# A change to a kernel

A Trainium2 kernel in raw Bass. Each change is traced through the code before it is run; then its result is given, and at the end why.

## The inputs

From the reference program:

~~~python
kernel_name = 'mk_cond_seq_d1_seqx_r2_440f1b'
~~~

The reference program's inputs, by name, type and shape:

~~~text
x: float32 [8, 512, 576]
cond_1152: float32 [8, 576]
L0_cond_qkv_w: float32 [576, 1728]
L0_cond_qkv_b: float32 [1728]
L0_cond_out_w: float32 [576, 576]
L0_cond_out_b: float32 [576]
L0_cond_w1: float32 [576, 2304]
L0_cond_b1: float32 [2304]
L0_cond_w2: float32 [2304, 576]
L0_cond_b2: float32 [576]
L0_cond_ada_w: float32 [576, 3456]
L0_cond_ada_b: float32 [3456]
~~~

## The kernel

This version passes the check below. Parts that the changes do not touch are left out, as marked.

~~~python
import concourse.bass as bass
from concourse import mybir
F32 = mybir.dt.float32
F32R = mybir.dt.float32r
ACT = mybir.ActivationFunctionType
ALU = mybir.AluOpType
AX_X = mybir.AxisListType.X
B, T, D = 8, 512, 576
H, HD = 16, 36
E = 4 * D
P = 128
EPS = 1e-6
NT = T // P
NK = 5
TAIL = D - 4 * P
DP = NK * P
NQ = 4
HQ = H // NQ
NC = 2 * D // P
QW = HQ * HD
UN = 2 * H
VW = 2 * HD + 1
MW = HD + 2
HALF = D // 2
NJ = E // P
YA = 256
YB = D - YA
T_BANK = (1, 0, 1, 0, 0)
SCALE = float(HD) ** -0.5
# ... lines 30 to 38 stand in the diff
    def __init__(self, nc, base):
        self.nc, self.at = nc, base
    def tile(self, name, shape, dtype=F32):
        n = 4
        for s in shape[1:]:
            n *= s
        t = self.nc.alloc_sbuf_tensor_at(name, shape, dtype, offset=self.at)
        self.at += (n + 31) // 32 * 32
        return t
def f32(ap):
# ... lines 49 to 73 stand in the diff
def bank_of(job):
    kind = job[0]
    if kind == "T":
# ... lines 77 to 85 stand in the diff
N_SCORE = HQ * NT
class Uses:
    def __init__(self, first, jobs, b=0):
        self.first, self.jobs, self.b = first, jobs, b
    def full(self, job):
        return self.first + self.jobs.index(job) + 1
# ... lines 92 to 94 left out
def body_uses(b, has_next):
    return Uses(b * N_BODY + len(PROLOGUE), in_order(JOBS[has_next]), b)
def conditioned_block(nc, x, cond_t, wqk, bqk, wv, bv, wo, bo, w1, b1, w2, b2, ada_w, ada_b, out):
    base = (nc.sbuf_base + 63) // 64 * 64
    lay = Layout(nc, base)
    sem = nc.alloc_semaphore
# ... lines 101 to 106 stand in the diff
    rstd = lay.tile("rstd", [P, NT])
    eps_half = lay.tile("eps_half", [P, 2, NT])
# ... lines 109 to 122 left out
    wo_lo = lay.tile("wo_lo", [P, NK - 1, D], F32R)
    y_hi = lay.tile("y_hi", [P, NK, T], F32R)
# ... lines 125 to 135 stand in the diff
    pv_at = lay.at
    pv_lo = lay.tile("pv_lo", [VW, 2, T], F32R)
    pv_end = lay.at
    lay.at = pv_at
    pv_f = lay.tile("pv_f", [VW, 2, T])
# ... lines 141 to 144 left out
    v_sb = lay.tile("v_sb", [P, NT, H, VW], F32R)
# ... lines 146 to 149 left out
    lay.at = e_at
    e_f = lay.tile("e_f", [P, 2, 2 * T])
    lay.at = e_at
    at_hi = lay.tile("at_hi", [P, 2, NK, P], F32R)
    at_lo = lay.tile("at_lo", [P, 2, NK, P], F32R)
    lay.at = shared
    raw = [lay.tile(f"raw{i}", [P, NK, D]) for i in range(4)]
    cond_sb = lay.tile("cond_sb", [P, NK, B])
    cond_e = lay.tile("cond_e", [P, NK, B])
# ... lines 159 to 164 stand in the diff
    w1_lo = lay.tile("w1_lo", [P, NK - 1, E], F32R)
    w2_hi = lay.tile("w2_hi", [P, NJ, D], F32R)
# ... lines 167 to 180 left out
    lay.at = raw_at
    raw2 = [lay.tile(f"raw2_{i}", [P, RAW]) for i in range(3)]
    assert lay.at <= b_end <= nc.sbuf_usable_end, b_end
    mm = [nc.alloc_psum_tensor(f"mm{i}", [P, 512], F32) for i in range(2)]
    pv = [nc.alloc_psum_tensor(f"pv{i}", [P, 512], F32) for i in range(2)]
    sct = nc.alloc_psum_tensor("sct", [P, 2, 512], F32)
# ... lines 187 to 192 stand in the diff
    s_raw = sem("s_raw")
    s_rawk = [sem(f"s_rawk{i}") for i in range(4)]
    s_cond = sem("s_cond")
# ... lines 196 to 201 stand in the diff
    xn_in = sem("xn_in")
    xr_in = sem("xr_in")
    modt_in = sem("modt_in")
    m2_in = sem("m2_in")
# ... lines 206 to 211 left out
    ytmp_done = sem("ytmp_done")
    yhi_done = sem("yhi_done")
    y_done = sem("y_done")
# ... lines 215 to 221 stand in the diff
    scs_full = sem("scs_full")
    scs_free = sem("scs_free")
    neg_hi = sem("neg_hi")
    neg_done = sem("neg_done")
# ... lines 226 to 231 left out
    pv_out = sem("pv_out")
    pvhi_done = sem("pvhi_done")
# ... lines 234 to 239 stand in the diff
    r_add = sem("r_add")
    x1_out = sem("x1_out")
    sp_steps = sem("sp_steps")
    a_over = sem("a_over")
    sems_b = {n: sem("b_" + n) for n in (
        "small w_hi w_lo mm_full xn_in xr_in modt_in m5_in chain var_done rstd_done c5_done"
        " scaled xhat_done ztmp_done zhi_done z_done g_done hhi_done h_done m2_done yo_done"
        " o_add out").split()}
    def gather_mod(eng, section, b, done):
        src = mods[section:section + 2, b, :]
        for n in range(2):
            eng.dma_start(modt[:, n, 0:4], src[n, 0:4 * P].rearrange("(k p) -> p k", p=P)).then_inc(done, 16)
        tail = src[:, 4 * P:D].rearrange("s (p o) -> p s o", o=1)
        eng.dma_start(modt[0:TAIL, :, 4:5], tail).then_inc(done, 16)
        eng.dma_start(modt[TAIL:P, :, 4:5], tail).then_inc(done, 16)
# ... lines 255 to 263 left out
    def _(sp):
        def write_chunk(b, c):
            sp.wait_ge(p_done, b * NC + c + 1)
            sp.dma_start(qk_scr[b, :, c * P:(c + 1) * P, :].rearrange("h p t -> p h t"),
                         f32(dense[:, c % 2, :, :])).then_inc(dense_out[c % 2], 16)
        def load_stack(b, q, units=None):
            for c in CHUNKS[q] if q == 0 else (CHUNKS[q][0] - 1,) + CHUNKS[q]:
                sp.wait_ge(dense_out[c % 2], slot_writes(b, c) + 16)
                sp.sem_inc(sp_steps, 1)
            if units is not None:
                sp.wait_ge(sct_full, units)
            par = q % 2
            for dst, first, parts in ((qs[par], 0, (0, 1, 0)), (ks[par], QW, (0, 0, 1))):
                at = 2 * QW * q + first
                for n, part in enumerate(parts):
                    sp.dma_start(f32(dst[n * HD:(n + 1) * HD, :, :]),
                                 qk_scr[b, part, at:at + QW, :].rearrange("(i r) t -> r i t", r=HD)
                                 ).then_inc(stack_in[par], 16)
        def load_neg(count, q):
            sp.wait_ge(neg_done, count)
# ... lines 284 to 290 stand in the diff
            sp.sem_inc(s, 16)
        sp.sem_inc(x1_out, 16)
        load_rows(sp, cond_sb, cond_t, s_small)
# ... lines 294 to 303 stand in the diff
            sp.wait_ge(s_mod_row, 2 * s + 2)
            sp.dma_start(mods[s], mod_row[:, s % 2, :]).then_inc(s_mod_out[s % 2], 16)
            if s + 2 < 6:
                load_rows(sp, raw[s % 2], ada_w[:, (s + 2) * D:(s + 3) * D], s_ada[s % 2])
            if s == 1:
                for i in range(2):
                    sp.wait_ge(s_mod_out[i], 16)
                gather_mod(sp, 0, 0, modt_in)
        for i, w in enumerate((wv, wo)):
            sp.wait_ge(s_w_hi, i + 1)
            sp.wait_ge(s_w_lo, 2 * i + 2)
# ... lines 315 to 354 stand in the diff
        with sp.Fori(0, B - 1) as b:
            body(b, True)
        body(B - 1, False)
        sp.wait_ge(x1_out, 64 * B + 16)
# ... lines 359 to 361 left out
        for n in range(10):
# ... lines 363 to 365 left out
            slot, done = raw2[n % 3], s_rawk[n % 3]
# ... lines 367 to 401 left out
    def _(pool):
# ... lines 403 to 417 left out
        pool.affine_select(out=merge_f[:, 0:HD], in_=merge_f[:, 0:HD], compare_op=ALU.not_equal, fill=1.0,
                           base=0, pattern=[[-1, HD]], channel_multiplier=1).then_inc(s_const, 1)
        pool.wait_ge(s_const, 8)
        pool.affine_select(out=merge_f[:, :], in_=merge_f[:, :], compare_op=ALU.not_equal, fill=1.0,
                           base=-HD, pattern=[[-1, MW]], channel_multiplier=1).then_inc(s_const, 1)
        inverse_deviation(1, var_done, rstd_done)
        pool.wait_ge(s_w_hi, 4)
        pool.wait_ge(s_w_lo, 8)
# ... lines 426 to 431 stand in the diff
        pool.wait_ge(s_const, 12)
        pool.memset(f32(v_sb[:, :, :, VW - 1:VW]), 1.0).then_inc(s_const, 1)
        pool.sem_inc(r_add, 1)
        def body(b, has_next):
            for h in range(H):
# ... lines 437 to 443 stand in the diff
                    pool.tensor_tensor(c2_sb[:, :], c2_sb[:, :], m2_sb[:, :], ALU.mult).then_inc(c2_done, 1)
                    pool.wait_ge(c2_done, b * (NT + 1) + 1)
                    pool.wait_ge(xr_in, b * 64 + 64)
                if H // 2 + 2 <= h < H // 2 + 2 + NT:
                    t = h - H // 2 - 2
                    pool.tensor_tensor(xt[:, t, 0:D], xt[:, t, 0:D], c2_sb[:, :], ALU.add).then_inc(c2_done, 1)
            for t in range(NT):
# ... lines 451 to 453 left out
                pool.tensor_tensor(xt[:, t, 0:D], xt[:, t, 0:D], resid_tmp[:, :], ALU.add).then_inc(r_add, 1)
# ... lines 455 to 461 left out
        def body_b(b, has_next):
# ... lines 463 to 465 left out
            pool.wait_ge(s["xr_in"], b * 64 + 64)
            for t in range(NT):
                pool.tensor_tensor(xr[:, t, :], xr[:, t, :], c5_sb[:, :], ALU.add).then_inc(s["c5_done"], 1)
# ... lines 469 to 474 left out
    def _(act):
        def chunk_hi(b, c, uses):
            act.wait_ge(mm_full, uses.full(("P", c)))
# ... lines 478 to 488 stand in the diff
                act.wait_ge(modt_in, b * 64 + 64)
            else:
                act.wait_ge(y_done, b * NK + k)
            act.activation(y_tmp[:, :], mm[bank_of(("T", k))][:, :], ACT.Identity,
# ... lines 493 to 499 stand in the diff
            act.activation(dst[:, :, col:col + D], raw[2 + n % 2][:, :, :], ACT.Copy).then_inc(s_w_hi, 1)
        act.wait_ge(s_const, 9)
        act.activation(merge[:, :], merge_f[:, :], ACT.Copy).then_inc(s_const, 1)
# ... lines 503 to 512 stand in the diff
        act.sem_inc(pv_out, 2)
        def head_out(b, h, uses):
            act.wait_ge(pv_done, b * UN + 2 * h + 4)
            if h >= 2:
                act.wait_ge(mm_full, uses.full(("O", h - 2)))
            act.activation(pv_f[:, h % 2, :], pv[h % 2][0:VW, :], ACT.Copy).then_inc(pv_out, 1)
            act.activation(pv_hi[:, h % 2, :], pv[h % 2][0:VW, :], ACT.Copy).then_inc(pvhi_done, 1)
        def body(b, has_next):
            uses = body_uses(b, has_next)
            for unit in range(UN):
                n = b * UN + unit
                act.wait_ge(sct_full, n + 2)
                act.wait_ge(pv_done, n + 1)
                act.activation(e_f[:, unit % 2, :].rearrange("p (k t) -> p k t", k=2), sct[:, :, :],
                               ACT.Exp, scale=SCALE).then_inc(sct_free, 1)
                act.wait_ge(sct_free, n + 2)
# ... lines 529 to 537 stand in the diff
                        q = job[1]
                        act.wait_ge(mm_full, uses.full(job))
                        before = (q - 1) % NQ
                        act.wait_ge(rows_in[before % 2], b * 64 + 32 * (before // 2) + 32)
# ... lines 542 to 559 stand in the diff
        body(B - 1, False)
        act.wait_ge(at_hi_done, 2 * NT * B)
        act.sem_inc(a_over, 1)
        s = sems_b
        for n in range(10):
            act.wait_ge(s_rawk[n % 3], 48 + 16 * (n // 3 + 1) + (16 if n % 3 == 1 and n >= 4 else 0))
# ... lines 566 to 604 left out
    def _(dve):
# ... lines 606 to 613 left out
        def normalise(b, tile, rs, sc, done, t):
            if t == 0:
                dve.wait_ge(rs, b * 2 + 2)
            dve.tensor_scalar(tile[:, t, 0:D], tile[:, t, 0:D], moments[:, t, 0:1], rstd[:, t:t + 1],
                              ALU.subtract, ALU.mult).then_inc(sc, 1)
            dve.wait_ge(sc, b * NT + t + 1)
            dve.tensor_copy(tile[:, t, D:DP], tile[:, t, 4 * P:D]).then_inc(done, 1)
        def y_low(b, k, hi_sem, hi_t, lo_t, tmp, done):
            dve.wait_ge(hi_sem, b * NK + k + 1)
            dve.tensor_tensor(lo_t[:, k, :], tmp[:, :], f32(hi_t[:, k, :]), ALU.subtract).then_inc(done, 1)
        def chunk_low(b, c, uses):
            dve.wait_ge(p_hi, b * NC + c + 1)
# ... lines 626 to 643 stand in the diff
            dve.tensor_reduce(rowmax[:, t, q * HQ + i:q * HQ + i + 1], scs[:, tile % 2, :], AX_X, ALU.max
                              ).then_inc(scs_free, 1)
        def neg_low(count, q, uses):
            bank = bank_of(("M", q))
            dve.wait_ge(neg_hi, count)
            dve.tensor_tensor(negmax[:, 1, :], mm[bank][0:HQ, :], f32(negmax[:, 0, :]), ALU.subtract
                              ).then_inc(neg_done, 1)
# ... lines 651 to 654 left out
        dve.tensor_scalar(cond_e[:, :, :], cond_e[:, :, :], 1.0, None, ALU.add).then_inc(s_cond, 1)
# ... lines 656 to 661 left out
        def mod_half(s, half):
# ... lines 663 to 666 left out
            cols = slice(half * HALF, (half + 1) * HALF)
# ... lines 668 to 670 left out
        def weights_low(n):
            dst, hi, col = ((wqk_lo, wqk_hi, 0), (wqk_lo, wqk_hi, D), (wv_lo, wv_hi, 0), (wo_lo, wo_hi, 0))[n]
# ... lines 673 to 676 left out
            dve.tensor_tensor(hi[TAIL:P, 4, col:col + D], r[TAIL:P, 4, :], f32(hi[TAIL:P, 4, col:col + D]),
                              ALU.subtract).then_inc(s_w_lo, 1)
# ... lines 679 to 683 left out
        pro = Uses(0, PROLOGUE)
# ... lines 685 to 688 left out
        weights_low(3)
# ... lines 690 to 701 stand in the diff
        def norm(b, h, uses):
            bank = bank_of(("O", h))
            dve.wait_ge(mm_full, uses.full(("O", h)))
            src = mm[bank][:, 0:NT * 64].rearrange("p (t c) -> p t c", c=64)
            dve.reciprocal(rden[:, h % 4, :, :], src[:, :, HD:HD + 1]).then_inc(rden_done, 1)
            dve.wait_ge(rden_done, b * H + h + 1)
            dve.tensor_tensor(attn[:, :, h * HD:(h + 1) * HD], src[:, :, 0:HD],
                              rden[:, h % 4, :, :].to_broadcast([P, NT, HD]), ALU.mult).then_inc(o_done, 1)
        def body(b, has_next):
            uses = body_uses(b, has_next)
            for unit in range(UN):
# ... lines 713 to 715 left out
                sn = (b * NQ + q + 1) * N_SCORE
                for tile in tiles[:2]:
                    max_of(sn + tile, (q + 1) % NQ, tile)
                dve.wait_ge(ehi_done, n + 1)
                dve.tensor_tensor(e_lo[:, unit % 2, :], e_f[:, unit % 2, :], f32(e_hi[:, unit % 2, :]),
# ... lines 721 to 729 stand in the diff
                    max_of(sn + tile, (q + 1) % NQ, tile)
                for job in JOBS[has_next][unit]:
                    if job[0] == "M":
                        neg_low(b * NQ + q + 2, job[1], uses)
# ... lines 734 to 757 stand in the diff
                    bank = bank_of(("Y", t, half))
                    cols = slice(half * HALF, (half + 1) * HALF)
                    dve.wait_ge(mm_full, uses.full(("Y", t, half)))
                    if half == 0:
                        dve.wait_ge(r_add, b * NT + t + 1)
                    if t == 0 and half == 0:
                        dve.wait_ge(m2_in, b * 32 + 32)
                    dve.tensor_tensor(resid_tmp[:, cols], mm[bank][:, 0:HALF], m2_sb[:, cols], ALU.mult
                                      ).then_inc(yb_done, 1)
            transposed_low(0)
            for t in range(NT):
                if t + 1 < NT:
                    transposed_low(t + 1)
                times_m2(t)
        with dve.Fori(0, B - 1) as b:
            body(b, True)
        body(B - 1, False)
        dve.wait_ge(yb_done, 2 * NT * B + 1)
# ... lines 776 to 779 left out
        for n in range(10):
            dve.wait_ge(s["w_hi"], n + 1)
            r = raw2[n % 3]
            if n < 4:
                dve.tensor_tensor(w1_lo[:, n, :], r[:, :], f32(w1_hi[:, n, :]), ALU.subtract).then_inc(s["w_lo"], 1)
# ... lines 785 to 842 left out
    def _(pe):
        def bank_free(uses, job):
            b, last = uses.b, uses.before(job)
            if last is None:
                if uses.jobs is not PROLOGUE:
# ... lines 848 to 866 stand in the diff
            for k in chunks:
                if before is not None:
                    before(k)
                terms = [(w_hi, y_h), (w_hi, y_l)] + ([(w_lo, y_h)] if k < NK - 1 else [])
                for n, (w, y) in enumerate(terms):
                    last = pe.matmul(acc, w(k), y(k), start=(k == 0 and n == 0), stop=(k == NK - 1 and n == 1))
            return last
        def project(b, c, uses, part=None):
            job = ("P", c)
            if part != 1:
                bank_free(uses, job)
                if c == 0:
                    pe.wait_ge(y_done, b * NK + NK)
            cols = slice(c * P, (c + 1) * P)
            last = split_product(mm[bank_of(job)][:, :], lambda k: wqk_hi[:, k, cols],
                                 lambda k: wqk_lo[:, k, cols], lambda k: y_hi[:, k, :],
                                 lambda k: y_lo[:, k, :], (range(NK), range(2), range(2, NK))[
                                     0 if part is None else part + 1])
            if part != 0:
                last.then_inc(mm_full, 1)
        def project_v(half, t, uses):
            job = ("V", half, t)
            bank = bank_of(job)
            bank_free(uses, job)
            cols = slice(half * HALF, (half + 1) * HALF)
            toks = slice(t * P, (t + 1) * P)
            acc = mm[bank][:, 0:HALF]
            n = 0
            for k in range(NK - 1):
                for lhs, rhs in ((y_hi, wv_hi), (y_hi, wv_lo), (y_lo, wv_hi)):
                    pe.matmul(acc, lhs[:, k, toks], rhs[:, k, cols], start=(n == 0), stop=False)
                    n += 1
            pe.matmul(acc, y_hi[:, 4, toks], wv_hi[:, 4, cols], start=False, stop=False)
            pe.matmul(acc, y_lo[:, 4, toks], wv_hi[:, 4, cols], start=False, stop=True).then_inc(mm_full, 1)
        def transpose_y(k, uses):
            job = ("T", k)
            bank = bank_of(job)
            bank_free(uses, job)
            for t in range(NT):
                last = pe.transpose(mm[bank][:, t * P:(t + 1) * P], xt[:, t, k * P:(k + 1) * P], ident[:, :])
# ... lines 907 to 913 left out
        def maxima(q, uses):
            job = ("M", q)
            bank = bank_of(job)
            bank_free(uses, job)
            for t in range(NT):
                last = pe.matmul(mm[bank][0:HQ, t * P:(t + 1) * P], rowmax[:, t, q * HQ:(q + 1) * HQ],
# ... lines 920 to 922 left out
        for s in range(6):
            pe.wait_ge(s_ada[s % 2], 48 * (s // 2 + 1))
            for half in range(2):
                if s >= 1:
                    pe.wait_ge(s_mod_row, 2 * s - 1 + half)
                for k in range(NK):
                    rows = P if k < NK - 1 else TAIL
                    last = pe.matmul(scs[0:B, half, 0:HALF], cond_s[0:rows, k, :],
                                     raw[s % 2][0:rows, k, half * HALF:(half + 1) * HALF],
                                     start=(k == 0), stop=(k == NK - 1))
                last.then_inc(s_mod_full, 1)
        pro = Uses(0, PROLOGUE)
        pe.wait_ge(s_const, 7)
        pe.wait_ge(xhat_done, NT)
# ... lines 937 to 947 stand in the diff
            scores(n, 0, n)
        pe.wait_ge(scs_free, N_SCORE)
        maxima(0, pro)
        pe.sem_inc(sct_full, 1)
# ... lines 952 to 958 stand in the diff
            pe.wait_ge(elo_done, b * UN + unit + 1)
            if pair == 0:
                pe.wait_ge(pv_out, b * H + h + 1)
            for kk in range(2):
                for part, e in enumerate((e_hi, e_lo)):
                    last = pe.matmul(pv[h % 2][0:VW, :], v_sb[:, 2 * pair + kk, h, :],
# ... lines 965 to 967 left out
            last.then_inc(pv_done, 1)
        def merge_head(b, h, uses):
            job = ("O", h)
            pe.wait_ge(pvlo_done, b * H + h + 1)
            bank_free(uses, job)
            for t in range(NT):
                for n, part in enumerate((pv_hi, pv_lo)):
                    last = pe.matmul(mm[bank_of(job)][:, 64 * t:64 * t + MW], part[:, h % 2, t * P:(t + 1) * P],
                                     merge[:, :], start=(n == 0), stop=(n == 1))
            last.then_inc(mm_full, 1)
        def body(b, has_next):
            uses = body_uses(b, has_next)
            for unit in range(UN):
# ... lines 981 to 991 left out
                for kk in range(2):
                    kt = 2 * (unit % 2) + kk
                    last = pe.matmul(sct[:, kk, :], ks[par][:, h % HQ, kt * P:(kt + 1) * P],
                                     qs[par][:, h % HQ, :], start=True, stop=True)
                last.then_inc(sct_full, 1)
                nq = (q + 1) % NQ
                tiles = SCORE_TILES.get(u, ()) if q < 3 or has_next else ()
                sn = (b * NQ + q + 1) * N_SCORE
                if tiles and tiles[0] == 0:
                    nb = b if q < 3 else b + 1
                    pe.wait_ge(stack_in[nq % 2], nb * 192 + 96 * (nq // 2) + 96)
                for tile in tiles[:1]:
# ... lines 1004 to 1010 stand in the diff
                        if job[1] == 0:
                            pe.wait_ge(xhat_done, b * NT + 2 * NT)
# ... lines 1013 to 1019 stand in the diff
                    product(b, unit - 1)
                for tile in tiles[2:]:
                    scores(sn + tile, nq, tile)
                for job in JOBS[has_next][unit]:
                    if job[0] == "M":
                        pe.wait_ge(scs_free, sn + N_SCORE)
                        maxima(job[1], uses)
# ... lines 1027 to 1044 stand in the diff
                    job = ("Y", t, half)
                    bank = bank_of(job)
                    bank_free(uses, job)
                    cols = slice(half * HALF, (half + 1) * HALF)
                    acc = mm[bank][:, 0:HALF]
                    n = 0
                    for k in range(NK - 1):
                        for lhs, rhs in ((at_hi, wo_hi), (at_hi, wo_lo), (at_lo, wo_hi)):
                            pe.matmul(acc, lhs[:, t % 2, k, :], rhs[:, k, cols], start=(n == 0), stop=False)
                            n += 1
                    pe.matmul(acc, at_hi[:, t % 2, 4, :], wo_hi[:, 4, cols], start=False, stop=False)
                    pe.matmul(acc, at_lo[:, t % 2, 4, :], wo_hi[:, 4, cols], start=False, stop=True
# ... lines 1057 to 1066 stand in the diff
        pe.wait_ge(mm_full, len(PROLOGUE) + N_BODY * (B - 1) + len(in_order(JOBS[False])))
        pe.sem_inc(a_over, 1)
        s = sems_b
        pe.wait_ge(s["w_lo"], 10)
        def transpose_b(b, k):
            bank = T_BANK[k]
# ... lines 1073 to 1078 left out
            for t in range(NT):
                last = pe.transpose(mm[bank][:, t * P:(t + 1) * P], xn[:, t, k * P:(k + 1) * P], ident[:, :])
            last.then_inc(s["mm_full"], 1)
        def up(b, j):
            bank = (j + 1) % 2
# ... lines 1084 to 1087 left out
            cols = slice(j * P, (j + 1) * P)
# ... lines 1089 to 1092 left out
        def down(b, j):
# ... lines 1094 to 1096 left out
            for t in range(NT):
                toks = slice(t * P, (t + 1) * P)
                pair = y_pair[t // 2][:, YA * (t % 2):YA * (t % 2) + YA]
                for n, (lhs, rhs) in enumerate(((h_hi, w2_hi), (h_hi, w2_lo), (h_lo, w2_hi))):
# ... lines 1101 to 1103 left out
                    last = pe.matmul(y_own[t][:, 0:YB], lhs[:, j % 2, toks], rhs[:, j, YA:D],
# ... lines 1105 to 1129 left out
def kernel(**inputs):
# ... lines 1131 to 1146 left out
    for name, v in laid.items():
        v = _np.ascontiguousarray(v)
        arrays[f"in_{name}"] = v
        args.append(nc.dram_tensor(f"in_{name}", v.shape, _mybir.dt.from_np(v.dtype), kind="ExternalInput").ap())
    args.append(nc.dram_tensor("out_x", (B, T, D), F32, kind="ExternalOutput").ap())
# ... lines 1152 to 1154 left out
~~~

## The check

Each version is built for the chip and then run in the instruction-level simulator with its race detector on. The run must end, and the outputs must be finite and agree with the reference within bounds. A version can fail by a data race, a semaphore race, a deadlock, NaN or inf, wrong values, a read of memory that it has not written, or a refusal by the build. The simulator fills memory that was never written with NaN and refuses most reads of bytes that still belong to an earlier tile.

## Change 1, to the kernel above

~~~diff
--- before.py
+++ after.py
@@ -30,9 +30,14 @@
 RAW = E
 CHUNKS = {0: (0, 1, 2), 1: (3, 4), 2: (5, 6), 3: (7, 8)}
 def v_count(uses, half, t):
+    place = half * NT + t
     if uses.jobs is PROLOGUE:
-        return t
-    return uses.b * 2 * NT + NT + (1 - half) * NT + t
+        return place
+    return uses.b * 2 * NT + place + (0 if place >= NT + 2 else 2 * NT)
+def p_batch(uses, c):
+    if uses.jobs is PROLOGUE:
+        return 0
+    return uses.b if c == NC - 1 else uses.b + 1
 def slot_writes(b, c):
     return b * 16 * (5 - c % 2) + 16 * (c // 2) + 16
 class Layout:
@@ -49,25 +54,22 @@
     return ap.bitcast(F32)
 def unit_jobs(has_next):
     jobs = {unit: [] for unit in range(UN)}
-    jobs[1], jobs[3] = [("P", 5)], [("P", 6)]
-    for t in range(NT):
-        jobs[4 + t] = [("V", 1, t)]
-    jobs[9], jobs[11] = [("P", 7)], [("P", 8)]
+    jobs[2], jobs[3], jobs[4] = [("P", NC - 1)], [("V", 1, 2)], [("V", 1, 3)]
     if has_next:
-        jobs[13], jobs[14], jobs[15] = [("T", 0), ("T", 1)], [("T", 2), ("T", 3)], [("T", 4)]
-        jobs[18], jobs[20], jobs[22] = [("P", 0)], [("P", 1)], [("P", 2)]
-        jobs[25], jobs[27] = [("P", 3)], [("P", 4)]
-        jobs[28], jobs[30] = [("V", 0, 0)], [("V", 0, 1)]
+        jobs[7], jobs[8], jobs[9] = [("T", 0), ("T", 1)], [("T", 2), ("T", 3)], [("T", 4)]
+        for c, unit in enumerate((11, 13, 15, 19, 21, 24, 31)):
+            jobs[unit] = [("P", c)]
+        for t, unit in enumerate((17, 22, 26, 28)):
+            jobs[unit] = [("V", 0, t)]
     for q in range(NQ if has_next else NQ - 1):
         jobs[8 * q + 6].append(("M", (q + 1) % NQ))
-    for h in range(H - 1):
-        jobs[2 * h + 3].append(("O", h))
-    jobs["flush"] = ([("V", 0, 2)] if has_next else []) + [("O", H - 1)] + ([("V", 0, 3)] if has_next else [])
-    for t in range(NT + 1):
-        if t < NT:
-            jobs["flush"] += [("XA", t), ("XB", t)]
-        if t > 0:
-            jobs["flush"] += [("Y", t - 1, 0), ("Y", t - 1, 1)]
+    for h in range(H - 2):
+        jobs[2 * h + 4].append(("O", h))
+    jobs["flush"] = [("O", H - 2)] + ([("P", 7)] if has_next else []) + [("O", H - 1)]
+    if has_next:
+        jobs["flush"] += [("V", 1, 0), ("V", 1, 1)]
+    for t in range(NT):
+        jobs["flush"] += [("Y", t, 0), ("Y", t, 1)]
     return jobs
 def in_order(jobs):
     return [j for k in list(range(UN)) + ["flush"] for j in jobs[k]]
@@ -77,9 +79,9 @@
         return job[1] % 2
     if kind == "Y":
         return job[2]
-    return 1 if kind in ("M", "O", "XB") else 0
-PROLOGUE = ([("T", k) for k in range(NK)] + [("P", c) for c in range(5)]
-            + [("V", 0, t) for t in range(NT)] + [("M", 0)])
+    return 1 if kind in ("M", "O") else 0
+PROLOGUE = ([("T", k) for k in range(NK)] + [("P", c) for c in range(NC - 1)]
+            + [("V", 0, t) for t in range(NT)] + [("V", 1, 0), ("V", 1, 1), ("M", 0)])
 JOBS = {True: unit_jobs(True), False: unit_jobs(False)}
 N_BODY = len(in_order(JOBS[True]))
 SCORE_TILES = {1: (0, 1, 2), 2: (3, 4, 5), 3: (6, 7, 8), 4: (9, 10, 11), 5: (12, 13, 14, 15)}
@@ -101,6 +103,7 @@
     mods = nc.dram_tensor("mods", [6, B, D], F32, kind="Internal").ap()
     qk_scr = nc.dram_tensor("qk_scr", [B, 2, 2 * D, T], F32, kind="Internal").ap()
     x1 = nc.dram_tensor("x1", [B, T, D], F32, kind="Internal").ap()
+    bias_o = nc.dram_tensor("bias_o", [D], F32, kind="Internal").ap()
     ident = lay.tile("ident", [P, P])
     stats = lay.tile("stats", [P, NT, 2, 6])
     moments = lay.tile("moments", [P, NT, 2])
@@ -125,11 +128,9 @@
     y_lo = lay.tile("y_lo", [P, NK, T], F32R)
     y_tmp = lay.tile("y_tmp", [P, T])
     dense = lay.tile("dense", [P, 2, 2, T], F32R)
-    v_tmp = lay.tile("v_tmp", [P, HALF])
     xt = lay.tile("xt", [P, NT, DP])
     attn = lay.tile("attn", [P, NT, DP])
     resid_tmp = lay.tile("resid_tmp", [P, D])
-    bv_sb = lay.tile("bv_sb", [P, D])
     c2_sb = lay.tile("c2_sb", [P, D])
     m2_sb = lay.tile("m2_sb", [P, D])
     pv_hi = lay.tile("pv_hi", [VW, 2, T], F32R)
@@ -159,6 +160,8 @@
     cond_s = lay.tile("cond_s", [P, NK, B])
     mod_row = lay.tile("mod_row", [B, 2, D])
     adab_sb = lay.tile("adab_sb", [B, 6, D])
+    bv_sb = lay.tile("bv_sb", [P, NK])
+    bo_row = lay.tile("bo_row", [1, D])
     assert lay.at <= a_end <= nc.sbuf_usable_end, (lay.at, a_end)
     lay.at = phase_base
     w1_hi = lay.tile("w1_hi", [P, NK, E], F32R)
@@ -187,6 +190,8 @@
     scs = nc.alloc_psum_tensor("scs", [P, 2, 512], F32)
     y_pair = pv
     y_own = [sct[:, 0, :], sct[:, 1, :], scs[:, 0, :], scs[:, 1, :]]
+    def at_psum(t, part):
+        return scs[:, t % 2, :] if part == 0 else pv[t % 2][:, 0:P]
     s_const = sem("s_const")
     s_small = sem("s_small")
     s_ada = [sem(f"s_ada{i}") for i in range(2)]
@@ -196,6 +201,9 @@
     s_mod_full = sem("s_mod_full")
     s_mod_row = sem("s_mod_row")
     s_mod_out = [sem(f"s_mod_out{i}") for i in range(2)]
+    s_bo_full = sem("s_bo_full")
+    s_bo_done = sem("s_bo_done")
+    s_bo_out = sem("s_bo_out")
     s_w_hi = sem("s_w_hi")
     s_w_lo = sem("s_w_lo")
     mm_full = sem("mm_full")
@@ -215,7 +223,6 @@
     p_hi = sem("p_hi")
     p_done = sem("p_done")
     dense_out = [sem(f"dense_out{i}") for i in range(2)]
-    vtmp_done = sem("vtmp_done")
     vhi_done = sem("vhi_done")
     v_done = sem("v_done")
     stack_in = [sem(f"stack_in{i}") for i in range(2)]
@@ -234,6 +241,7 @@
     pvlo_done = sem("pvlo_done")
     rden_done = sem("rden_done")
     o_done = sem("o_done")
+    x_full = sem("x_full")
     at_hi_done = sem("at_hi_done")
     at_done = sem("at_done")
     yb_done = sem("yb_done")
@@ -284,7 +292,7 @@
             for n in range(2):
                 sp.dma_start(f32(qs[q % 2][3 * HD + n:3 * HD + n + 1, :, :]), f32(negmax[:, n, :])
                              ).then_inc(rows_in[q % 2], 16)
-        def load_x(b, dst_cols, done):
+        def load_x(b, done):
             for t in range(NT):
                 sp.dma_start(xt[:, t, 0:D], x[b, t * P:(t + 1) * P, :]).then_inc(done, 16)
         for s in dense_out:
@@ -294,10 +302,12 @@
         for s in range(6):
             sp.dma_start(adab_sb[:, s, :], ada_b[s * D:(s + 1) * D].partition_broadcast(B)).then_inc(s_small, 16)
         sp.dma_start(bqk_sb[:, :], bqk).then_inc(s_small, 16)
-        sp.dma_start(bv_sb[:, :], bv.partition_broadcast(P)).then_inc(s_small, 16)
+        sp.dma_start(bv_sb[:, 0:4], bv[0:4 * P].rearrange("(k p) -> p k", p=P)).then_inc(s_small, 16)
+        sp.dma_start(bv_sb[0:TAIL, 4:5], bv[4 * P:D].rearrange("(p o) -> p o", o=1)).then_inc(s_small, 16)
+        sp.dma_start(bo_row[:, :], bo.rearrange("(o n) -> o n", o=1)).then_inc(s_small, 16)
         load_rows(sp, raw[0], ada_w[:, 0:D], s_ada[0])
         load_rows(sp, raw[1], ada_w[:, D:2 * D], s_ada[1])
-        load_x(0, None, xn_in)
+        load_x(0, xn_in)
         for i in range(2):
             load_rows(sp, raw[2 + i], wqk[:, i * D:(i + 1) * D], s_rawk[i])
         for s in range(6):
@@ -315,40 +325,52 @@
             load_rows(sp, raw[2 + i], w, s_rawk[2 + i])
         for i in range(2):
             sp.wait_ge(s_mod_out[i], 48)
-        for c in range(5):
+        for c in range(3):
             write_chunk(0, c)
         sp.wait_ge(s_w_hi, 4)
         sp.wait_ge(s_w_lo, 8)
+        sp.wait_ge(s_bo_done, 2)
+        sp.dma_start(bias_o.rearrange("(o n) -> o n", o=1), bo_row[:, :]).then_inc(s_bo_out, 16)
+        sp.wait_ge(s_bo_out, 16)
         sp.wait_ge(s_const, 12)
         load_stack(0, 0)
+        for c in range(3, 5):
+            write_chunk(0, c)
+        load_stack(0, 1)
+        for c in range(5, NC - 1):
+            write_chunk(0, c)
         load_neg(1, 0)
         def body(b, has_next):
-            for q in range(NQ):
-                nb, nq = (b, q + 1) if q < 3 else (b + 1, 0)
-                if q < 3 or has_next:
-                    load_stack(nb, nq, b * UN + 8 * q + 1)
-                if q == 0 and has_next:
-                    sp.wait_ge(x1_out, b * 64 + 16)
-                    load_x(b + 1, None, xn_in)
-                    sp.wait_ge(y_done, b * NK + NK)
-                    gather_mod(sp, 0, b + 1, modt_in)
-                if q == 2:
-                    if has_next:
-                        sp.wait_ge(mm_full, body_uses(b, has_next).full(("T", NK - 1)))
-                    else:
-                        sp.wait_ge(x1_out, b * 64 + 16)
-                    load_x(b, None, xr_in)
-                    sp.wait_ge(x1_out, b * 64 + 16)
-                    sp.dma_start(m2_sb[:, :], mods[2, b].partition_broadcast(P)).then_inc(m2_in, 16)
-                    sp.dma_start(c2_sb[:, :], bo.partition_broadcast(P)).then_inc(m2_in, 16)
-                if q < 2:
-                    write_chunk(b, 5 + 2 * q)
-                    write_chunk(b, 6 + 2 * q)
-                elif has_next:
-                    for c in CHUNKS[0] if q == 2 else CHUNKS[1]:
-                        write_chunk(b + 1, c)
-                if q < 3 or has_next:
-                    load_neg(b * NQ + q + 2, nq)
+            if has_next:
+                sp.wait_ge(x1_out, b * 64 + 16)
+                load_x(b + 1, xn_in)
+                sp.wait_ge(y_done, b * NK + NK)
+                gather_mod(sp, 0, b + 1, modt_in)
+            write_chunk(b, NC - 1)
+            load_neg(b * NQ + 2, 1)
+            load_stack(b, 2, b * UN + 8 + 1)
+            if has_next:
+                write_chunk(b + 1, 0)
+                sp.wait_ge(mm_full, body_uses(b, has_next).full(("T", NK - 1)))
+            sp.wait_ge(x1_out, b * 64 + 16)
+            load_x(b, xr_in)
+            sp.dma_start(m2_sb[:, :], mods[2, b].partition_broadcast(P)).then_inc(m2_in, 16)
+            sp.dma_start(c2_sb[:, :], bias_o.partition_broadcast(P)).then_inc(m2_in, 16)
+            if has_next:
+                write_chunk(b + 1, 1)
+            load_neg(b * NQ + 3, 2)
+            load_stack(b, 3, b * UN + 16 + 1)
+            if has_next:
+                for c in (2, 3, 4):
+                    write_chunk(b + 1, c)
+            load_neg(b * NQ + 4, 3)
+            if has_next:
+                load_stack(b + 1, 0, b * UN + 24 + 1)
+                write_chunk(b + 1, 5)
+                load_neg(b * NQ + 5, 0)
+                write_chunk(b + 1, 6)
+                load_stack(b + 1, 1, b * UN + UN + 1)
+                write_chunk(b + 1, 7)
             for t in range(NT):
                 sp.wait_ge(r_add, b * NT + t + 2)
                 sp.dma_start(x1[b, t * P:(t + 1) * P, :], xt[:, t, 0:D]).then_inc(x1_out, 16)
@@ -426,6 +448,7 @@
         pool.wait_ge(s_mod_row, 12)
         for i in range(2):
             pool.wait_ge(s_mod_out[i], 48)
+        pool.wait_ge(s_bo_out, 16)
         for i in range(2):
             pool.wait_ge(s_const, 10 + i)
             pool.memset(f32(ks[i][96:3 * HD + 2, :, :]), 1.0).then_inc(s_const, 1)
@@ -437,7 +460,7 @@
                 pool.wait_ge(pvhi_done, b * H + h + 1)
                 pool.tensor_tensor(pv_lo[:, h % 2, :], pv_f[:, h % 2, :], f32(pv_hi[:, h % 2, :]), ALU.subtract
                                    ).then_inc(pvlo_done, 1)
-                if h == 3 and has_next:
+                if h == 1 and has_next:
                     inverse_deviation(b + 2, var_done, rstd_done)
                 if h == H // 2 + 2:
                     pool.wait_ge(m2_in, b * 32 + 32)
@@ -478,11 +501,12 @@
             act.wait_ge(dense_out[c % 2], slot_writes(b, c))
             act.activation(dense[:, c % 2, 0, :], mm[bank_of(("P", c))][:, :], ACT.Identity,
                            bias=bqk_sb[:, c:c + 1]).then_inc(p_hi, 1)
-        def v_high(n, half, t):
-            act.wait_ge(vtmp_done, n)
+        def v_high(half, t, uses):
+            act.wait_ge(mm_full, uses.full(("V", half, t)))
             hd = H // 2
             act.activation(v_sb[:, t, half * hd:(half + 1) * hd, 0:HD],
-                           v_tmp[:, :].rearrange("p (h d) -> p h d", d=HD), ACT.Copy).then_inc(vhi_done, 1)
+                           mm[bank_of(("V", half, t))][:, 0:HALF].rearrange("p (h d) -> p h d", d=HD),
+                           ACT.Copy).then_inc(vhi_done, 1)
         def modulate(b, k, uses):
             act.wait_ge(mm_full, uses.full(("T", k)))
             if k == 0:
@@ -493,7 +517,7 @@
                            bias=modt[:, 0, k:k + 1], scale=modt[:, 1, k:k + 1]).then_inc(ytmp_done, 1)
             act.wait_ge(ytmp_done, b * NK + k + 1)
             act.activation(y_hi[:, k, :], y_tmp[:, :], ACT.Copy).then_inc(yhi_done, 1)
-        act.wait_ge(s_small, 48 + 96 + 32)
+        act.wait_ge(s_small, 48 + 96 + 64)
         act.activation(cond_e[:, :, :], cond_sb[:, :, :], ACT.Exp, scale=-1.0).then_inc(s_cond, 1)
         for n, (dst, col) in enumerate(((wqk_hi, 0), (wqk_hi, D), (wv_hi, 0), (wo_hi, 0))):
             act.wait_ge(s_rawk[n], 48)
@@ -503,10 +527,10 @@
         pro = Uses(0, PROLOGUE)
         for k in range(NK):
             modulate(0, k, pro)
-        for c in range(5):
+        for c in range(NC - 1):
             chunk_hi(0, c, pro)
-        for t in range(NT):
-            v_high(t + 1, 0, t)
+        for half, t in [(0, t) for t in range(NT)] + [(1, 0), (1, 1)]:
+            v_high(half, t, pro)
         act.wait_ge(mm_full, pro.full(("M", 0)))
         act.activation(negmax[:, 0, :], mm[bank_of(("M", 0))][0:HQ, :], ACT.Copy).then_inc(neg_hi, 1)
         act.sem_inc(sct_free, 1)
@@ -529,9 +553,9 @@
                 act.activation(e_hi[:, unit % 2, :], e_f[:, unit % 2, :], ACT.Copy).then_inc(ehi_done, 1)
                 for job in JOBS[has_next][unit]:
                     if job[0] == "P":
-                        chunk_hi(b if job[1] >= 5 else b + 1, job[1], uses)
+                        chunk_hi(p_batch(uses, job[1]), job[1], uses)
                     elif job[0] == "V":
-                        v_high(v_count(uses, job[1], job[2]) + 1, job[1], job[2])
+                        v_high(job[1], job[2], uses)
                     elif job[0] == "T":
                         modulate(b + 1, job[1], uses)
                     elif job[0] == "M":
@@ -542,18 +566,18 @@
                         act.activation(negmax[:, 0, :], mm[bank_of(job)][0:HQ, :], ACT.Copy).then_inc(neg_hi, 1)
                 if unit % 2 == 0 and unit >= 2:
                     head_out(b, unit // 2 - 1, uses)
+            if has_next:
+                chunk_hi(b + 1, 7, uses)
             head_out(b, H - 1, uses)
             if has_next:
-                for t in (2, 3):
-                    v_high(v_count(uses, 0, t) + 1, 0, t)
-            for t in range(NT):
-                for part, (lo, hi) in (("XA", (0, 4)), ("XB", (4, 5))):
-                    act.wait_ge(mm_full, uses.full((part, t)))
-                    if t >= 2:
+                v_high(1, 0, uses)
+                v_high(1, 1, uses)
+            for t in range(NT):
+                for n, (lo, hi) in enumerate(((0, 4), (4, 5))):
+                    act.wait_ge(x_full, b * 2 * NT + 2 * t + n + 1)
+                    if t >= 2 and n == 0:
                         act.wait_ge(mm_full, uses.full(("Y", t - 2, 1)))
-                    w = (hi - lo) * P
-                    act.activation(at_hi[:, t % 2, lo:hi, :],
-                                   mm[bank_of((part, t))][:, 0:w].rearrange("p (k t) -> p k t", t=P),
+                    act.activation(at_hi[:, t % 2, lo:hi, :], at_psum(t, n).rearrange("p (k t) -> p k t", t=P),
                                    ACT.Copy).then_inc(at_hi_done, 1)
         with act.Fori(0, B - 1) as b:
             body(b, True)
@@ -626,18 +650,12 @@
             bank = bank_of(("P", c))
             dve.scalar_tensor_tensor(dense[:, c % 2, 1, :], mm[bank][:, :], bqk_sb[:, c:c + 1],
                                      f32(dense[:, c % 2, 0, :]), ALU.add, ALU.subtract).then_inc(p_done, 1)
-        def v_low(n, half, t, uses):
-            bank = bank_of(("V", half, t))
-            dve.wait_ge(mm_full, uses.full(("V", half, t)))
-            if not (isinstance(n, int) and n == 0):
-                dve.wait_ge(v_done, n)
-            dve.tensor_tensor(v_tmp[:, :], mm[bank][:, 0:HALF], bv_sb[:, half * HALF:(half + 1) * HALF],
-                              ALU.add).then_inc(vtmp_done, 1)
-            dve.wait_ge(vhi_done, n + 1)
-            hd = H // 2
-            hs = slice(half * hd, (half + 1) * hd)
-            dve.tensor_tensor(v_sb[:, t, hs, HD:2 * HD], v_tmp[:, :].rearrange("p (h d) -> p h d", d=HD),
-                              f32(v_sb[:, t, hs, 0:HD]), ALU.subtract).then_inc(v_done, 1)
+        def v_low(half, t, uses):
+            dve.wait_ge(vhi_done, v_count(uses, half, t) + 1)
+            heads = slice(half * H // 2, (half + 1) * H // 2)
+            dve.tensor_tensor(v_sb[:, t, heads, HD:2 * HD],
+                              mm[bank_of(("V", half, t))][:, 0:HALF].rearrange("p (h d) -> p h d", d=HD),
+                              f32(v_sb[:, t, heads, 0:HD]), ALU.subtract).then_inc(v_done, 1)
         def max_of(n, q, tile):
             dve.wait_ge(scs_full, n + 1)
             i, t = divmod(tile, NT)
@@ -690,12 +708,16 @@
         for k in range(NK):
             dve.wait_ge(ytmp_done, k + 1)
             y_low(0, k, yhi_done, y_hi, y_lo, y_tmp, y_done)
-        for c in range(5):
+        for half in range(2):
+            cols = slice(half * HALF, (half + 1) * HALF)
+            dve.wait_ge(s_bo_full, half + 1)
+            dve.tensor_tensor(bo_row[:, cols], pv[half][0:1, 0:HALF], bo_row[:, cols], ALU.add).then_inc(s_bo_done, 1)
+        for c in range(NC - 1):
             chunk_low(0, c, pro)
-        for t in range(NT):
+        for half, t in [(0, t) for t in range(NT)] + [(1, 0), (1, 1)]:
             if t == 0:
                 dve.wait_ge(s_const, 13)
-            v_low(t, 0, t, pro)
+            v_low(half, t, pro)
         for n in range(N_SCORE):
             max_of(n, 0, n)
         neg_low(1, 0, pro)
@@ -721,9 +743,9 @@
                                   ALU.subtract).then_inc(elo_done, 1)
                 for job in JOBS[has_next][unit]:
                     if job[0] == "P":
-                        chunk_low(b if job[1] >= 5 else b + 1, job[1], uses)
+                        chunk_low(p_batch(uses, job[1]), job[1], uses)
                     elif job[0] == "V":
-                        v_low(v_count(uses, job[1], job[2]), job[1], job[2], uses)
+                        v_low(job[1], job[2], uses)
                     elif job[0] == "T":
                         y_low(b + 1, job[1], yhi_done, y_hi, y_lo, y_tmp, y_done)
                 for tile in tiles[2:]:
@@ -734,24 +756,23 @@
                     elif job[0] == "O":
                         norm(b, job[1], uses)
                 if has_next:
-                    for t in {6: (0, 1), 7: (2, 3)}.get(unit, ()):
+                    for t in {3: (0, 1), 4: (2, 3)}.get(unit, ()):
                         moments_of(b + 1, xt, xn_in, chain, var_done, t)
-                    for t in {8: (0, 1), 9: (2,), 10: (3,)}.get(unit, ()):
+                    for t in {5: (0, 1), 6: (2, 3)}.get(unit, ()):
                         normalise(b + 1, xt, rstd_done, scaled, xhat_done, t)
-            if has_next:
-                v_low(v_count(uses, 0, 2), 0, 2, uses)
+            norm(b, H - 2, uses)
+            if has_next:
+                chunk_low(b + 1, 7, uses)
             norm(b, H - 1, uses)
             dve.wait_ge(o_done, b * (H + 1) + H)
             dve.tensor_copy(attn[:, :, D:DP], attn[:, :, 4 * P:D]).then_inc(o_done, 1)
             if has_next:
-                v_low(v_count(uses, 0, 3), 0, 3, uses)
+                v_low(1, 0, uses)
+                v_low(1, 1, uses)
             def transposed_low(t):
-                for part, (lo, hi), k in (("XA", (0, 4), 0), ("XB", (4, 5), 1)):
-                    bank = bank_of((part, t))
-                    w = (hi - lo) * P
-                    dve.wait_ge(at_hi_done, b * 2 * NT + 2 * t + k + 1)
-                    dve.tensor_tensor(at_lo[:, t % 2, lo:hi, :],
-                                      mm[bank][:, 0:w].rearrange("p (k t) -> p k t", t=P),
+                for n, (lo, hi) in enumerate(((0, 4), (4, 5))):
+                    dve.wait_ge(at_hi_done, b * 2 * NT + 2 * t + n + 1)
+                    dve.tensor_tensor(at_lo[:, t % 2, lo:hi, :], at_psum(t, n).rearrange("p (k t) -> p k t", t=P),
                                       f32(at_hi[:, t % 2, lo:hi, :]), ALU.subtract).then_inc(at_done, 1)
             def times_m2(t):
                 for half in range(2):
@@ -848,19 +869,17 @@
                     pe.wait_ge(yb_done, b * 2 * NT + 1)
                 return
             kind, n = last[0], last[1]
-            nxt = 0 if uses.jobs is PROLOGUE else 1
+            prologue = uses.jobs is PROLOGUE
             if kind == "T":
-                pe.wait_ge(ytmp_done, (b + nxt) * NK + n + 1)
+                pe.wait_ge(ytmp_done, (0 if prologue else b + 1) * NK + n + 1)
             elif kind == "P":
-                pe.wait_ge(p_done, (b + (nxt if n < 5 else 0)) * NC + n + 1)
+                pe.wait_ge(p_done, p_batch(uses, n) * NC + n + 1)
             elif kind == "V":
-                pe.wait_ge(vtmp_done, v_count(uses, n, last[2]) + 1)
+                pe.wait_ge(v_done, v_count(uses, n, last[2]) + 1)
             elif kind == "M":
-                pe.wait_ge(neg_done, b * NQ + (n - 1) % NQ + 2 if nxt else 1)
+                pe.wait_ge(neg_done, 1 if prologue else b * NQ + (n - 1) % NQ + 2)
             elif kind == "O":
                 pe.wait_ge(o_done, b * (H + 1) + n + 1)
-            elif kind in ("XA", "XB"):
-                pe.wait_ge(at_done, b * 2 * NT + 2 * n + (2 if kind == "XB" else 1))
             else:
                 pe.wait_ge(yb_done, b * 2 * NT + 2 * n + last[2] + 2)
         def split_product(acc, w_hi, w_lo, y_h, y_l, chunks=range(NK), before=None):
@@ -937,11 +956,21 @@
         for k in range(NK):
             transpose_y(k, pro)
         pe.wait_ge(s_w_lo, 4)
-        for c in range(5):
+        for c in range(3):
+            project(0, c, pro)
+        pe.wait_ge(s_rawk[3], 48)
+        for half in range(2):
+            for k in range(NK):
+                rows = P if k < NK - 1 else TAIL
+                last = pe.matmul(pv[half][0:1, 0:HALF], bv_sb[0:rows, k:k + 1],
+                                 raw[3][0:rows, k, half * HALF:(half + 1) * HALF],
+                                 start=(k == 0), stop=(k == NK - 1))
+            last.then_inc(s_bo_full, 1)
+        for c in range(3, NC - 1):
             project(0, c, pro)
         pe.wait_ge(s_w_lo, 6)
-        for t in range(NT):
-            project_v(0, t, pro)
+        for half, t in [(0, t) for t in range(NT)] + [(1, 0), (1, 1)]:
+            project_v(half, t, pro)
         pe.wait_ge(stack_in[0], 96)
         pe.wait_ge(s_mod_row, 12)
         for n in range(N_SCORE):
@@ -952,7 +981,8 @@
         pe.sem_inc(pv_done, 2)
         pe.wait_ge(s_w_lo, 8)
         pe.wait_ge(s_const, 13)
-        pe.wait_ge(vtmp_done, NT)
+        pe.wait_ge(v_done, NT + 2)
+        pe.wait_ge(s_bo_done, 2)
         pe.wait_ge(neg_done, 1)
         def product(b, unit):
             h, pair = divmod(unit, 2)
@@ -1004,7 +1034,7 @@
                     scores(sn + tile, nq, tile)
                 for job in JOBS[has_next][unit]:
                     if job[0] == "P":
-                        project(b if job[1] >= 5 else b + 1, job[1], uses, 1)
+                        project(p_batch(uses, job[1]), job[1], uses, 1)
                     elif job[0] == "V":
                         project_v(job[1], job[2], uses)
                     elif job[0] == "T":
@@ -1013,7 +1043,7 @@
                         transpose_y(job[1], uses)
                 for job in JOBS[has_next].get(unit + 1, ()):
                     if job[0] == "P":
-                        project(b if job[1] >= 5 else b + 1, job[1], uses, 0)
+                        project(p_batch(uses, job[1]), job[1], uses, 0)
                 for tile in tiles[1:2]:
                     scores(sn + tile, nq, tile)
                 if unit >= 1:
@@ -1027,18 +1057,20 @@
                     elif job[0] == "O":
                         merge_head(b, job[1], uses)
             product(b, UN - 1)
-            if has_next:
-                project_v(0, 2, uses)
+            merge_head(b, H - 2, uses)
+            if has_next:
+                project(b + 1, 7, uses)
             merge_head(b, H - 1, uses)
             if has_next:
-                project_v(0, 3, uses)
+                project_v(1, 0, uses)
             def transpose_attn(t):
-                for job, ks_ in ((("XA", t), range(4)), (("XB", t), (4,))):
-                    bank = bank_of(job)
-                    bank_free(uses, job)
-                    for m, k in enumerate(ks_):
-                        last = pe.transpose(mm[bank][:, m * P:(m + 1) * P], attn[:, t, k * P:(k + 1) * P], ident[:, :])
-                    last.then_inc(mm_full, 1)
+                for n, chunks in enumerate((range(4), (4,))):
+                    if t >= 2:
+                        pe.wait_ge(at_done, b * 2 * NT + 2 * (t - 2) + n + 1)
+                    for m, k in enumerate(chunks):
+                        last = pe.transpose(at_psum(t, n)[:, m * P:(m + 1) * P], attn[:, t, k * P:(k + 1) * P],
+                                            ident[:, :])
+                    last.then_inc(x_full, 1)
             def output(t):
                 pe.wait_ge(at_done, b * 2 * NT + 2 * t + 2)
                 for half in range(2):
@@ -1057,10 +1089,13 @@
                               ).then_inc(mm_full, 1)
             pe.wait_ge(o_done, b * (H + 1) + H + 1)
             transpose_attn(0)
-            for t in range(NT):
-                if t + 1 < NT:
-                    transpose_attn(t + 1)
+            transpose_attn(1)
+            if has_next:
+                project_v(1, 1, uses)
+            for t in range(NT):
                 output(t)
+                if t + 2 < NT:
+                    transpose_attn(t + 2)
         with pe.Fori(0, B - 1) as b:
             body(b, True)
         body(B - 1, False)
~~~

### Trace

1. Hunks in order.
- v_count, p_batch: new counts for V and P jobs.
- unit_jobs: P, V, T and O move to other units. XA and XB leave the flush, and P 7, O 14, V(1,0) and V(1,1) enter it.
- bank_of: XB is dropped. PROLOGUE grows to P 0..7, V(0,0..3), V(1,0), V(1,1), M 0.
- Layout: bias_o in DRAM. v_tmp goes, bv_sb becomes [P, NK] after adab_sb, and bo_row [1, D] is new.
- at_psum: scs banks and pv banks take the attention transposes.
- Semaphores: s_bo_full, s_bo_done, s_bo_out and x_full are new; vtmp_done goes.
- SP: bias loads, the bias_o store, and a new order of chunk writes, stacks and x loads.
- Pool: a wait on s_bo_out, and the variance step moves to h == 1.
- ACT: v_high reads PSUM directly, prologue counts change, and flush order and x_full change.
- DVE: v_low, the bo_row add before the chunk loop, and new flush order.
- PE: bank_free, bias matmuls after three projections, and a new flush.

2. SP small loads. The s_small count was 48 + 96 + 32. The bv load becomes two DMAs and bo_row adds one, so 16 of the old 32 (bv) become 48, giving 64 beside bqk's 16. The ACT wait `48 + 96 + 64` equals the full sum of the issued increments, so every load has landed when it passes.

3. V counts. PROLOGUE does V places 0..5, so v_done reaches 6, matching `pe.wait_ge(v_done, NT + 2)`. In body b, V(1,2) has place 6, giving count 8b + 6, and V(1,3) gives 8b + 7. V(0,0) has place 0, giving 8b + 8, and V(1,1) has place 5, giving 8b + 13. The next body starts at 8(b+1) + 6 = 8b + 14. The sequence is gapless.

4. P counts. The prologue gives p_done 8. Body b does P 8 first, waiting for b*9 + 9, then P 0 for (b+1)*9 + 1 = 9b + 10. These are consecutive.

5. Attention transposes. Does transpose_attn(0) overwrite pv[0] while ACT still reads it? PE first waits `o_done, b * (H + 1) + H + 1`. That needs norm of head 15, which needs merge_head(15), which waits for pvlo_done. Pool's pv_lo waits for pvhi_done from head_out, so both ACT reads are over. For t = 2, the at_done wait covers the DVE read of the same slot, which itself follows the ACT read through at_hi_done. Before the next body, output(3) waits for at_done 8b + 8, so scs and pv are released. at_hi for t = 2 waits for Y(0,1), which is the last reader of that half. Closed.

6. Does v_high in the prologue now write v_sb too early, since the DVE wait on s_const 13 no longer stands in front of it? ACT runs chunk_hi(0, 7) first, which waits for dense_out[1] >= 16*3 + 16 = 64. That needs the store of chunk 5. SP issues that store after its waits on s_mod_out 48, s_bo_out 16 and s_const 12, so the stores out of mod_row and bo_row are over by then. The dependence is indirect but present. It also makes the prologue depend on the bias path, so that path is followed next.

7. Prologue on PE, with banks first. bank_of begins `if kind == "T":` followed by line 77, `return job[1] % 2`. Y returns job[2]. Everything else returns `1 if kind in ("M", "O") else 0`, so all P jobs and V jobs use bank 0. PE executes
`for c in range(3): project(0, c, pro)`
and only then the bias matmuls that end in `last.then_inc(s_bo_full, 1)`.

8. project(0, 0, pro): part is None, so bank_free runs. The last job in bank 0 is T 4, so it waits for ytmp_done >= 5, then y_done >= 5. DVE's y_low loop supplies the latter, and project 0 runs and increments mm_full.

9. project(0, 1, pro): the previous bank 0 job is P 0. bank_free takes the branch
`pe.wait_ge(p_done, p_batch(uses, n) * NC + n + 1)`,
where p_batch returns 0 for the prologue and n = 0, so the wait is p_done >= 1. The body of `before` is left out. Its result is used as the previous job of the same bank, and even if P alternated over the two mm banks, project(0, 2) would wait on P 0 in the same way.

10. Who increments p_done? Only chunk_low does, on DVE: `ALU.add, ALU.subtract).then_inc(p_done, 1)`. SP's write_chunk(0, 0) waits for p_done >= 1 as the mark of chunk 0, so an initial seed would break its meaning. None is printed.

11. DVE's order in the prologue is the y_low loop over k, and then
`for half in range(2): ... dve.wait_ge(s_bo_full, half + 1)` and the bo_row add, and then
`for c in range(NC - 1): chunk_low(0, c, pro)`.
The first chunk_low therefore stands behind s_bo_full >= 1.

12. Can s_bo_full reach 1 another way? Its only increments are the two on the PE bias matmuls, which stand after project(0, 2). PE's queue may pull a weight load ahead, but matmuls start and complete in program order, and a semaphore wait ahead of them holds the queue. DVE is strict FIFO, per the Trainium skill's TensorE page ("TensorE: Matmul & The Clock Gate"), so chunk_low cannot pass the blocked add.

13. State at the stop: PE has finished project 0 and waits for p_done 1 with p_done = 0. ACT has done chunk_hi(0, 0), since dense_out[0] was seeded with 16, so p_hi = 1. DVE waits for s_bo_full 1 with s_bo_full = 0. SP waits for p_done 1 in write_chunk(0, 0), and Pool waits for s_bo_out 16. No remaining engine can move either count. The cycle is PE → p_done → DVE → s_bo_full → PE.

14. Remaining places, briefly. The bias matmuls read raw[3], which holds wo after `pe.wait_ge(s_rawk[3], 48)`, and rows 0:64 for k = 4, matching the bv_sb tail load. Output is one partition by 288 fp32, within a bank. DVE's operand pv[half] is its only PSUM input. load_stack(b + 1, 1) waits for sct_full 32b + 33, which is unit 31's count, so the old qs[1] and ks[1] are no longer read. None of these is reached before the stop.

15. Weighing: the circular wait arises in the prologue at the second projection on every schedule, before any output is written. No race or value fault precedes it in the printed lines. The forecast is a deadlock between PE and DVE in the prologue.

Verdict before the run: it deadlocks (chance of passing: 3 in 100).

### Result

The version deadlocked.

~~~text
DeadlockException: Deadlock detected!
simulate(): machine quiescent with 50 timeline(s) still parked — deadlock:
  core 0 I-1123: parked on SemWait { wait: SyncWait { sync_type: semaphore, id: 119, ant_name: Some("mm_full"), wait_mode: sem_ge_imm, wait_value: Some(7), wait_reg: None }, receive_overhead_ns: 4 }
  core 0 I-197: parked on SemWait { wait: SyncWait { sync_type: semaphore, id: 134, ant_name: Some("p_done"), wait_mode: sem_ge_imm, wait_value: Some(1), wait_reg: None }, receive_overhead_ns: 0 }
  core 0 I-2438: parked on SemWait { wait: SyncWait { sync_type: semaphore, id: 114, ant_name: Some("s_bo_full"), wait_mode: sem_ge_imm, wait_value: Some(1), wait_reg: None }, receive_overhead_ns: 7 }
[cut]
~~~

## Trying a fix

Steps 9 to 13 found this fault: s_bo_full 1 is the wait of DVE, p_done 1 the missing count, and mm_full 7 the wait of ACT for P 1. The message is cut. DVE must supply p_done 1 to 3 before the bias add.

~~~diff
--- before.py
+++ after.py
@@ -709,9 +709,11 @@
             dve.wait_ge(ytmp_done, k + 1)
             y_low(0, k, yhi_done, y_hi, y_lo, y_tmp, y_done)
+        for c in range(3):
+            chunk_low(0, c, pro)
         for half in range(2):
             cols = slice(half * HALF, (half + 1) * HALF)
             dve.wait_ge(s_bo_full, half + 1)
             dve.tensor_tensor(bo_row[:, cols], pv[half][0:1, 0:HALF], bo_row[:, cols], ALU.add).then_inc(s_bo_done, 1)
-        for c in range(NC - 1):
+        for c in range(3, NC - 1):
             chunk_low(0, c, pro)
         for half, t in [(0, t) for t in range(NT)] + [(1, 0), (1, 1)]:
~~~

DVE now follows the order of PE: three chunks, the two bias adds, five chunks. Placing the adds after all eight would deadlock again, since chunk 5 needs the store of chunk 3, which SP holds until s_bo_done 2. Totals of p_done and s_bo_done stay as they were. The remaining risk is a fault in the new body or flush order that the stop hid; the counts recounted there close. Chance of passing: 85 in 100.

The patched version passed the check.

The run confirms the repair in the simulator; the patched version was not run on a chip. The patch cures the circle and gives up no part of the change. The cause's "must supply p_done 1 to 3" is false: `project(0, 2)` waits for count 2, so two chunks suffice before the add. The forecast's bar on all eight holds by the code but was not run. No other place needs mending.

## Why change 1 failed

The rule comes from the code: each queue meets its waits in the order written, so the chunks whose `p_done` counts PE waits for ahead of the bias matmuls have to stand ahead of the bias add on DVE. Here these are chunks 0 and 1; PE does not wait for chunk 2 before the bias matmuls. Before the change no bias stage stood in either queue, and both ran the same five chunks. The Trainium skill's TensorE page gives DVE a strict FIFO and lets PE only pull weight loads ahead, so a chip would hang too (not run).

The trace in hindsight. Steps 9 to 13 decided it, and they hold.

Two points rested on left-out lines: the body of `before` in step 9, and the absence of a `p_done` seed in step 10. The park at `p_done` 1 shows that no seed reached that value. Step 13 did not name ACT's next wait, which is the one for P 1, job 7 of the prologue.

The V counts, the P counts and the flush order lay behind the stop, so the first run settled nothing about them. The patched version left those hunks as they were and passed, so the simulator found no second fault there.

To carry over. When a new stage is put between the iterations of a loop on one engine, look at each partner engine that waits for the new stage. Ahead of that wait it must have done every iteration that the first engine needs in order to reach the stage. Here all projections share one PSUM bank, so in the prologue each projection after the first waits for the partner's previous chunk.
